# A change to a kernel

A Trainium2 kernel in Tile for eight cores. Each change is traced through the code before it is run; then its result is given, and at the end why.

## The inputs

From the reference program:

~~~python
kernel_name = 'mk_adaln_ffn_d1_seqx_r2_b68b1d'
~~~

The reference program's inputs, by name, type and shape, before any split over the cores:

~~~text
x: bfloat16 [8, 1024, 512]
cond_1024: bfloat16 [8, 512]
L0_cond_base_layer: bfloat16 [512, 512]
L0_cond_w1: bfloat16 [512, 512]
L0_cond_b1: bfloat16 [512]
L0_cond_w2: bfloat16 [512, 8192]
L0_cond_b2: bfloat16 [8192]
L0_cond_ln_g: bfloat16 [512]
L0_cond_ln_b: bfloat16 [512]
L0_ffn_weight: bfloat16 [512, 512]
L0_ffn_bias: bfloat16 [512]
~~~

## The kernel

This version passes the check below.

~~~python
import concourse.bass as bass
from concourse import mybir
from concourse.libnrt import CoreAddress, get_dma_mask_from_physical, logical_to_physical_core_id
from concourse.masks import make_identity
F32 = mybir.dt.float32
BF16 = mybir.dt.bfloat16
ALU = mybir.AluOpType
ACT = mybir.ActivationFunctionType
AX = mybir.AxisListType
ENG = mybir.EngineType
P = 128
T = 1024
D = 512
NB = 8
TB = T // P
DC = D // P
RANK = 8
HS = D // NB
AB = 2 * DC * RANK
LN_EPS = 1e-5
FP8_MAX = 448.0
C20 = float(2**20)
MAGIC = 1.5 * 2**14
CORES = ("core_a", "core_b", "hbm")
GROUPS = [list(range(8))]
NWARM = 5
NM = 2 * DC + 1
AMAX_FLOOR = max(1e-12, FP8_MAX / FP8_MAX)
def input_shard_spec():
    return {
        "x": (CORES, None, None),
        "L0_cond_w1": (None, CORES),
        "L0_cond_b1": (CORES,),
        "L0_cond_w2": (CORES, None),
        "L0_ffn_weight": (CORES, None),
    }
def kernel(tc, ins, outs):
    nc = tc.nc
    out = outs[0]
    x, cond = ins["x"], ins["cond_1024"]
    base, w1, b1 = ins["L0_cond_base_layer"], ins["L0_cond_w1"], ins["L0_cond_b1"]
    w2, b2 = ins["L0_cond_w2"], ins["L0_cond_b2"]
    ln_g, ln_b = ins["L0_cond_ln_g"], ins["L0_cond_ln_b"]
    wt, bias = ins["L0_ffn_weight"], ins["L0_ffn_bias"]
    pe, dve, act, pool, sp = nc.tensor, nc.vector, nc.scalar, nc.gpsimd, nc.sync
    with tc.sbuf_pool(name="sb", bufs=1) as sb, tc.psum_pool(name="ps", bufs=8) as ps:
        def S(shape, dt, name):
            return sb.tile(shape, dt, name=name, tag=name)
        def PS(shape, dt=F32):
            return ps.tile(shape, dt, name="ps", tag="ps")
        cond_s = S([NB, D], BF16, "cond_s")
        g_s = S([P, DC], BF16, "g_s")
        lb_s = S([P, DC], BF16, "lb_s")
        b1_s = S([1, HS], BF16, "b1_s")
        bias_b = S([P, D], BF16, "bias_b")
        w1_s = S([P, DC, HS], BF16, "w1_s")
        w2_s = S([P, DC, 2, D], BF16, "w2_s")
        base_s = S([P, DC, D], BF16, "base_s")
        x_s = S([P, TB, D], BF16, "x_s")
        w_s = S([HS, D], BF16, "w_s")
        ab_recv = S([P, D * 2], BF16, "ab_recv")
        b2_s = S([P, 2, DC, RANK], BF16, "b2_s")
        wm_recv = S([P, NB + 1], F32, "wm_recv")
        am_recv = S([P, NM * NB + 1], F32, "am_recv")
        wq_recv = S([P, NB, DC, HS], BF16, "wq_recv")
        y_out = S([P, TB, D], BF16, "y_out")
        gath = S([P, NB - 1, TB, D], BF16, "gath")
        with tc.collective(
            replica_groups=GROUPS,
            shared_outs=[ab_recv[:], wm_recv[:, 0:NB], am_recv[:, 0:NM * NB], wq_recv[:], gath[:]],
            sems=4 + TB + 5,
        ) as cc, tc.manual_schedule(engines={ENG.PE, ENG.DVE, ENG.Activation, ENG.Pool, ENG.SP}):
            sem_ab, sem_wm, sem_wq, sem_am, *sem_g = cc.sems
            xr = x[0, :, :].rearrange("(p t) d -> p t d", p=P)
            def load_w2(i):
                for h in range(2):
                    sp.dma_start(out=w2_s[h * HS:(h + 1) * HS, :, i, :],
                                 in_=w2[:, :].rearrange("p (h c i f) -> p h c i f", h=2, c=DC, i=2)[:, h, :, i, :])
            baser = base[:, :].rearrange("(c p) o -> p c o", p=P)
            sp.dma_start(out=x_s[:, 0:2, :], in_=xr[:, 0:2, :])
            act.dma_start(out=cond_s[:], in_=cond[:, :])
            sp.dma_start(out=x_s[:, 2:4, :], in_=xr[:, 2:4, :])
            sp.dma_start(out=base_s[:, :, 0:256], in_=baser[:, :, 0:256])
            gl = S([1, 1], F32, "gl")
            dve.memset(gl[:], 0.0)
            act.activation(gl[:], gl[:], ACT.Gelu)
            act.dma_start(out=w1_s[:], in_=w1[:, :].rearrange("(p c) i -> p c i", p=P))
            act.dma_start(out=g_s[:], in_=ln_g[:].rearrange("(p c) -> p c", p=P))
            act.dma_start(out=lb_s[:], in_=ln_b[:].rearrange("(p c) -> p c", p=P))
            sp.dma_start(out=base_s[:, :, 256:512], in_=baser[:, :, 256:512])
            sp.dma_start(out=w_s[:], in_=wt[:, :])
            sp.dma_start(out=b1_s[:], in_=b1[:].rearrange("(a o) -> a o", a=1))
            load_w2(0)
            load_w2(1)
            sp.dma_start(out=x_s[:, 4:6, :], in_=xr[:, 4:6, :])
            sp.dma_start(out=x_s[:, 6:8, :], in_=xr[:, 6:8, :])
            sp.dma_start(out=b2_s[:].rearrange("p h c r -> p (h c) r"),
                         in_=b2[:].rearrange("(h p r) -> p h r", p=P, r=RANK))
            zeros = S([P, D], BF16, "zeros")
            ident = S([P, P], BF16, "ident")
            ident_f = S([P, P], F32, "ident_f")
            nhalf = S([NB, 1], F32, "nhalf")
            ones_row = S([1, P], BF16, "ones_row")
            hT2 = S([P, 32], BF16, "hT2")
            sel = S([P, 2 * NB], BF16, "sel")
            apad = S([P, DC, 32], BF16, "apad")
            bpad = S([P, DC, DC, 32], BF16, "bpad")
            dve.memset(zeros[:], 0.0)
            make_identity(nc, ident_f[:])
            def warm(n):
                junk = PS([P, D])
                for _ in range(n):
                    pe.matmul(junk[:], lhsT=zeros[:, 0:P], rhs=zeros[:], start=True, stop=True)
            warm(NWARM)
            dve.tensor_copy(ident[:], ident_f[:])
            dve.memset(nhalf[:], -0.5)
            dve.memset(ones_row[:], 1.0)
            dve.memset(hT2[:], 0.0)
            dve.tensor_reduce(sel[:], ident[:].rearrange("p (s j) -> p j s", s=NB), AX.X, ALU.max)
            dve.memset(wm_recv[:, NB:NB + 1], 1e-12)
            dve.memset(am_recv[:, NM * NB:NM * NB + 1], AMAX_FLOOR)
            dve.memset(apad[:], 0.0)
            dve.memset(bpad[:], 0.0)
            xT = S([P, DC, TB, P], BF16, "xT")
            xp = {}
            def transpose_x(t, c):
                if c // 2 not in xp:
                    xp[c // 2] = PS([P, 2, 4, P], BF16)
                pe.transpose(xp[c // 2][:, c % 2, t - 4, :], x_s[:, t, c * P:(c + 1) * P], ident[:])
            def evac_x(c, eng):
                dst, src = xT[:, c, 4:8, :], xp[c // 2][:, c % 2, :, :]
                if eng is act:
                    act.copy(dst, src)
                else:
                    eng.tensor_copy(dst, src)
            st = S([NB, 6], F32, "st")
            mv = S([NB, 2], F32, "mv")
            rstd = S([NB, 1], F32, "rstd")
            ae = S([NB, P, DC], BF16, "ae")
            dve.bn_stats(st[:], cond_s[:])
            dve.bn_aggr(mv[:], st[:])
            dve.tensor_scalar(mv[:, 1:2], mv[:, 1:2], LN_EPS, None, ALU.add)
            pool.tensor_tensor(rstd[:], mv[:, 1:2], nhalf[:], ALU.pow)
            w1d = S([P, DC, 2, HS], BF16, "w1d")
            pool.tensor_copy(w1d[:], w1_s[:].unsqueeze(2).to_broadcast([P, DC, 2, HS]))
            b1d = S([1, 2, HS], BF16, "b1d")
            pool.tensor_copy(b1d[:], b1_s[:].unsqueeze(1).to_broadcast([1, 2, HS]))
            x0p = {}
            for g in range(2):
                for cp in range(2):
                    tp = x0p[g, cp] = PS([P, 2, 2, P], BF16)
                    for c in range(2):
                        for t in range(2):
                            pe.transpose(tp[:, c, t, :], x_s[:, 2 * g + t, (2 * cp + c) * P:(2 * cp + c + 1) * P], ident[:])
            def evac_x0(g, cp, eng):
                dst = xT[:, 2 * cp:2 * cp + 2, 2 * g:2 * g + 2, :].rearrange("p c t j -> p c (t j)")
                src = x0p[g, cp][:].rearrange("p c t j -> p c (t j)")
                if eng is act:
                    act.copy(dst, src)
                else:
                    eng.tensor_copy(dst, src)
            evac_x0(0, 0, act)
            evac_x0(0, 1, act)
            evac_x0(1, 0, dve)
            evac_x0(1, 1, act)
            def diag(c):
                blk = base_s[:, c, c * P:(c + 1) * P]
                dve.tensor_tensor(blk, blk, ident[:], ALU.add)
            diag(0)
            dve.tensor_scalar(ae[:].rearrange("b p c -> b (p c)"), cond_s[:], mv[:, 0:1], rstd[:],
                              ALU.subtract, ALU.mult)
            diag(1)
            yT = S([P, DC, TB, P], F32, "yT")
            ym = S([P, NM], F32, "ym")
            acc = {}
            def gemm(half, k, part=slice(0, DC)):
                if part.start in (None, 0):
                    acc[half, k] = PS([P, D])
                order = (1, 0, 2, 3) if half == 0 and k == 0 else (2, 0, 3, 1) if half else [(k + 1 + i) % DC for i in range(DC)]
                for i, c in list(enumerate(order))[part]:
                    pe.matmul(acc[half, k][:], lhsT=base_s[:, c, k * P:(k + 1) * P],
                              rhs=xT[:, c, half * 4:half * 4 + 4, :], start=(i == 0), stop=False)
            gemm(0, 0)
            aeT_p = PS([P, DC, NB], BF16)
            for c in range(DC):
                pe.transpose(aeT_p[:, c, :], ae[:, :, c], ident[:NB, :NB])
            aeT = S([P, DC, NB], BF16, "aeT")
            aeg = S([P, DC, NB], F32, "aeg")
            dve.tensor_tensor(aeg[:], aeT_p[:], g_s[:].unsqueeze(2).to_broadcast([P, DC, NB]), ALU.mult)
            dve.tensor_tensor(aeT[:], aeg[:], lb_s[:].unsqueeze(2).to_broadcast([P, DC, NB]), ALU.add)
            diag(2)
            diag(3)
            wT_p = PS([P, DC, HS], BF16)
            for k in range(DC):
                pe.transpose(wT_p[:, k, :], w_s[:, k * P:(k + 1) * P], ident[:HS, :HS])
            wT = S([P, DC * HS], BF16, "wT")
            wm = S([P, 1], F32, "wm")
            dve.tensor_copy(wT[:], wT_p[:].rearrange("p c o -> p (c o)"))
            dve.tensor_reduce(wm[:], wT[:], AX.X, ALU.max, apply_absolute_value=True)
            inc_wm = cc.remote_dma_broadcast_einops(wm_recv[:, 0:NB], wm[:], remote_sem=sem_wm,
                                                    repeat="R p f -> S p (R f)")
            cc.wait_inc(sem_wm, inc_wm, acquire=[wm_recv[:, 0:NB]])
            gemm(0, 1)
            h_p = PS([P, NB])
            pe.matmul(h_p[:], lhsT=b1d[:].rearrange("a h i -> a (h i)"), rhs=ones_row[:, 0:NB], start=True, stop=False)
            for c in range(DC):
                pe.matmul(h_p[:], lhsT=w1d[:, c, :, :].rearrange("p h i -> p (h i)"), rhs=aeT[:, c, :],
                          start=False, stop=(c == DC - 1))
            for h in range(2):
                act.activation(hT2[h * HS:(h + 1) * HS, h * NB:(h + 1) * NB], h_p[h * HS:(h + 1) * HS, :], ACT.Gelu)
            xb = S([P, TB, D], F32, "xb")
            ab_send = S([P, 2 * D], BF16, "ab_send")
            def make_ab(i):
                for q, eng in enumerate((act, dve)):
                    ab_p = PS([P, D // 2])
                    for c in range(DC):
                        pe.matmul(ab_p[32 * c:32 * c + 32, :], lhsT=hT2[:], rhs=w2_s[:, c, i, 256 * q:256 * q + 256],
                                  start=True, stop=True)
                    dst = ab_send[:, i * D + 256 * q:i * D + 256 * q + 256]
                    if eng is act:
                        act.copy(dst, ab_p[:])
                    else:
                        eng.tensor_copy(dst, ab_p[:])
            def gmax(recv, name):
                m = S([P, 1], F32, name + "_m")
                dve.tensor_reduce(m[:], recv, AX.X, ALU.max)
                tr = PS([P, P])
                pe.transpose(tr[:], m[:].to_broadcast([P, P]), ident_f[:])
                return tr
            gemm(0, 2)
            make_ab(0)
            gemm(0, 3, slice(0, 1))
            make_ab(1)
            gemm(0, 3, slice(1, DC))
            inc_ab = cc.remote_dma_broadcast_einops(ab_recv[:], ab_send[:], remote_sem=sem_ab,
                                                    rearrange="R (g S) f -> S (R g) f")
            cc.wait_inc(sem_ab, inc_ab, acquire=[ab_recv[:]])
            for t0 in (4, 6):
                for c in range(DC):
                    for t in (t0, t0 + 1):
                        transpose_x(t, c)
            evac_x(0, act)
            evac_x(1, act)
            wm_m = S([P, 1], F32, "w_m")
            dve.tensor_reduce(wm_m[:], wm_recv[:], AX.X, ALU.max)
            evac_x(2, dve)
            evac_x(3, dve)
            act.dma_start(out=bias_b[:], in_=bias[:].unsqueeze(0).to_broadcast([P, D]))
            ws = PS([P, 2, P])
            pe.transpose(ws[:, 0, :], wm_m[:].to_broadcast([P, P]), ident_f[:])
            gemm(1, 0, slice(0, 2))
            sum_p = ws[:, 1, :].rearrange("p (r c h) -> p r c h", r=RANK, c=DC)
            for r in range(RANK):
                pe.matmul(ws[:, 1, 16 * r:16 * r + 16], lhsT=ab_recv[:, r::RANK], rhs=sel[:], start=True, stop=True)
            gemm(1, 0, slice(2, DC))
            wsc = S([P, 1], F32, "w_s")
            wsn = S([P, 1], F32, "w_n")
            wg = S([P, 1], F32, "w_g")
            wq_mine = S([P, DC * HS], BF16, "wq_mine")
            wdl = S([P, DC * HS], F32, "wdl")
            dve.tensor_reduce(wg[:], ws[:, 0, :], AX.X, ALU.max)
            dve.reciprocal(wg[:], wg[:])
            dve.tensor_scalar(wsc[:], wg[:], FP8_MAX, FP8_MAX, ALU.mult, ALU.min)
            dve.tensor_tensor(apad[:, :, 0:RANK], sum_p[:, :, :, 0].rearrange("p r c -> p c r"), b2_s[:, 0, :, :], ALU.add)
            bsum = S([P, DC, RANK], BF16, "bsum")
            dve.tensor_tensor(bsum[:], sum_p[:, :, :, 1].rearrange("p r c -> p c r"), b2_s[:, 1, :, :], ALU.add)
            dve.tensor_scalar(wsn[:], wsc[:], -C20, None, ALU.mult)
            dve.tensor_copy(bpad[:, :, :, 0:RANK], bsum[:].unsqueeze(2).to_broadcast([P, DC, DC, RANK]))
            wsc448 = S([P, 1], F32, "w_s448")
            pool.tensor_scalar(wsc448[:], wsc[:], FP8_MAX, None, ALU.mult)
            dve.tensor_scalar(wdl[:], wT[:], wsc[:], C20 + 1.0, ALU.mult, ALU.mult)
            dve.scalar_tensor_tensor(wq_mine[:], wT[:], wsn[:], wdl[:], ALU.mult, ALU.add)
            u = [S([P, 4 * P], BF16, f"u{h}") for h in range(2)]
            u_p = []
            for half in range(2):
                up = PS([P, 4 * P])
                u_p.append(up)
                for c in range(DC):
                    pe.matmul(up[32 * c:32 * c + 32, :], lhsT=apad[:, c, :], rhs=xT[:, c, half * 4:half * 4 + 4, :],
                              start=True, stop=True)
                act.copy(u[half][:], up[:])
                if half == 0:
                    bt_p = PS([P, DC, P], BF16)
                    for k in range(DC):
                        pe.transpose(bt_p[:, k, :], bpad[:, k, :, :].rearrange("p c r -> p (c r)"), ident[:])
                    gemm(1, 1, slice(0, 2))
                    bt = S([P, DC, P], BF16, "bt")
                    dve.tensor_copy(bt[:], bt_p[:])
                    dve.tensor_scalar(wq_mine[:], wq_mine[:], MAGIC, MAGIC, ALU.add, ALU.subtract)
                    dve.tensor_scalar(wq_mine[:], wq_mine[:], FP8_MAX, -FP8_MAX, ALU.min, ALU.max)
                    inc_wq = cc.remote_dma_broadcast_einops(wq_recv[:].rearrange("p s k o -> p s (k o)"), wq_mine[:],
                                                            remote_sem=sem_wq, repeat="R p f -> S p R f")
                    for t in range(6):
                        pool.tensor_tensor(xb[:, t, :], x_s[:, t, :], bias_b[:], ALU.add)
            def correct(half, k):
                a = acc[half, k]
                pe.matmul(a[:], lhsT=bt[:, k, :], rhs=u[half][:], start=False, stop=True)
                dve.tensor_reduce(ym[:, half * 4 + k:half * 4 + k + 1], a[:], AX.X, ALU.max, apply_absolute_value=True)
                act.mul(yT[:, k, half * 4:half * 4 + 4, :].rearrange("p t j -> p (t j)"), a[:], FP8_MAX)
            for k in range(DC):
                correct(0, k)
                if k >= 2:
                    gemm(1, 1, slice(k, k + 1))
            correct(1, 0)
            correct(1, 1)
            gemm(1, 2)
            correct(1, 2)
            for h in range(2):
                t0 = 4 + 2 * h
                a = PS([P, 2 * P])
                for c in range(DC):
                    pe.matmul(a[:], lhsT=base_s[:, c, 3 * P:4 * P], rhs=xT[:, c, t0:t0 + 2, :], start=(c == 0), stop=False)
                pe.matmul(a[:], lhsT=bt[:, 3, :], rhs=u[1][:, 256 * h:256 * h + 256], start=False, stop=True)
                dve.tensor_reduce(ym[:, 7 + h:8 + h], a[:], AX.X, ALU.max, apply_absolute_value=True)
                act.mul(yT[:, 3, t0:t0 + 2, :].rearrange("p t j -> p (t j)"), a[:], FP8_MAX)
            warm(5)
            inc_am = cc.remote_dma_broadcast_einops(am_recv[:, 0:NM * NB], ym[:], remote_sem=sem_am,
                                                    repeat="R p f -> S p (R f)")
            cc.wait_inc(sem_am, inc_am, acquire=[am_recv[:, 0:NM * NB]])
            cc.wait_inc(sem_wq, inc_wq, acquire=[wq_recv[:]])
            for t in range(6, TB):
                pool.tensor_tensor(xb[:, t, :], x_s[:, t, :], bias_b[:], ALU.add)
            ytr = gmax(am_recv[:], "y")
            warm(7)
            yg = S([P, 1], F32, "y_g")
            ysc = S([P, 1], F32, "y_s")
            ysn = S([P, 1], F32, "y_n")
            dve.tensor_reduce(yg[:], ytr[:], AX.X, ALU.max)
            dve.reciprocal(ysc[:], yg[:])
            s2 = S([P, 1], F32, "s2")
            def ybuf(dt, name, bufs=3):
                return sb.tile([P, DC, P], dt, name=name, tag=name, bufs=bufs)
            def dl_dve(t, dl, ks):
                dve.tensor_scalar(dl[:, ks, :], yT[:, ks, t, :], ysc[:], C20 + 1.0, ALU.mult, ALU.mult)
            def dl_act(t, dl, ks):
                xs = ybuf(F32, "xs")
                act.activation(xs[:, ks, :], yT[:, ks, t, :], ACT.Copy, scale=ysc[:])
                act.activation(dl[:, ks, :], xs[:, ks, :], ACT.Copy, scale=C20 + 1.0)
            def q_a(t, dl, qt, ks):
                dve.scalar_tensor_tensor(qt[:, ks, :], yT[:, ks, t, :], ysn[:], dl[:, ks, :], ALU.mult, ALU.add)
            def q_b(qt, ks):
                dve.tensor_scalar(qt[:, ks, :], qt[:, ks, :], MAGIC, MAGIC, ALU.add, ALU.subtract)
            def q_c(qt, qT, ks):
                dve.tensor_scalar(qT[:, ks, :], qt[:, ks, :], FP8_MAX, -FP8_MAX, ALU.min, ALU.max)
            def ffn(qT):
                ops = [PS([P, D // 2]) for _ in range(2)]
                for h in range(2):
                    for k in range(DC):
                        pe.matmul(ops[h][:], lhsT=qT[:, k, :], rhs=wq_recv[:, 4 * h:4 * h + 4, k, :],
                                  start=(k == 0), stop=(k == DC - 1))
                return ops
            ALL, KA, KB = slice(0, DC), slice(0, DC - 1), slice(DC - 1, DC)
            dl, qt, qT = ybuf(F32, "dl"), ybuf(BF16, "qt"), ybuf(BF16, "qT")
            dl_dve(0, dl, KA)
            dl_act(0, dl, KB)
            dve.tensor_scalar(ysn[:], ysc[:], -C20, None, ALU.mult)
            dve.tensor_tensor(s2[:], ysc[:], wsc448[:], ALU.mult)
            q_a(0, dl, qt, KA)
            q_a(0, dl, qt, KB)
            q_b(qt, KA)
            q_b(qt, KB)
            q_c(qt, qT, KA)
            q_c(qt, qT, KB)
            dve.reciprocal(s2[:], s2[:])
            def epilogue(t, op, o0, o1):
                dve.scalar_tensor_tensor(y_out[:, t, o0:o1], op[:], s2[:], xb[:, t, o0:o1], ALU.mult, ALU.add)
            def quant_a(t):
                dl, qt = ybuf(F32, "dl"), ybuf(BF16, "qt")
                dl_act(t, dl, ALL)
                q_a(t, dl, qt, ALL)
                return qt
            pieces = []
            ops = ffn(qT)
            for t in range(1, TB + 1):
                for h in range(2):
                    epilogue(t - 1, ops[h], 256 * h, 256 * h + 256)
                    if t == 1 and h == 0:
                        qt = quant_a(1)
                    elif t < TB and h == (t == 1):
                        q_b(qt, ALL)
                    if t < TB and h:
                        qT = ybuf(BF16, "qT")
                        q_c(qt, qT, ALL)
                    if t == 1 and h == 0:
                        pieces += [(0, slice(0, P // 2), 0, 256), (0, slice(P // 2, P), 0, 256)]
                    elif t <= 4:
                        pieces.append((t - 1, slice(0, P), 256 * h, 256 * h + 256))
                    elif h:
                        pieces.append((t - 1, slice(0, P), 0, D))
                if t < 4:
                    warm(4 - t)
                if t < TB:
                    ops = ffn(qT)
                    if t < TB - 1:
                        qt = quant_a(t + 1)
            for arm in tc.SwitchCoreId(engines=[ENG.Pool, ENG.SP], n=128):
                r = arm.logical % 8
                root = arm.logical - r
                dst = logical_to_physical_core_id(root, 0)
                if r:
                    me = logical_to_physical_core_id(arm.logical, 0)
                    to = CoreAddress.from_physical(dst)
                    mask = get_dma_mask_from_physical(me, dst)
                    for i, (t, js, o0, o1) in enumerate(pieces):
                        cc.remote_dma(gath[js, r - 1, t, o0:o1], y_out[js, t, o0:o1], remote_sem=sem_g[i],
                                      pid=to.pnc, routing_id=to.rid, dma_engine_mask=mask)
                else:
                    orr = out[:, :, :].rearrange("b (p t) d -> p b t d", p=P)
                    n = sum(bin(get_dma_mask_from_physical(logical_to_physical_core_id(arm.logical + b, 0), dst)).count("1")
                            for b in range(1, NB))
                    for t in range(TB):
                        pool.dma_start(out=orr[:, 0, t, :], in_=y_out[:, t, :])
                    for i, (t, js, o0, o1) in enumerate(pieces):
                        cc.wait_inc(sem_g[i], n, acquire=[gath[js, :, t, o0:o1]])
                        sp.dma_start(out=orr[js, 1:NB, t, o0:o1], in_=gath[js, :, t, o0:o1])
~~~

## The check

Each version is built for the chip and then run in the instruction-level simulator with its race detector on. The run must end, and the outputs must be finite and agree with the reference within bounds. A version can fail by a data race, a semaphore race, a deadlock, NaN or inf, wrong values, a read of memory that it has not written, or a refusal by the build. The simulator fills memory that was never written with NaN and refuses most reads of bytes that still belong to an earlier tile. Tile gives a tile its slot at its first write; tiles of one tag take their slots in the order in which the code first writes them, while other ready work may be reordered; a deadlock over slots is found when the kernel is built. The race detector takes semaphore waits and drains, with what follows from them, as order. Queue order serves between TensorE's matmuls and transposes, except in the row-tile case below; on another engine it does not order a compute instruction's write after an earlier compute instruction's read, whatever the distance. It also counts as data races, when nothing orders them, two engines on one PSUM bank and 32-partition quadrant, reads included; two matmuls from different row tiles of one tiling mode into one bank and quadrant; and two Pool instructions in which different Q7 cores both read or both write the same 16 partitions, the cores being counted from each operand's start partition. A wait on an engine's compute instruction covers its earlier compute instructions. Most reads of SBUF or PSUM bytes last written under another tensor's name are refused, padding included.

## Change 1, to the kernel above

~~~diff
--- before.py
+++ after.py
@@ -96,6 +96,7 @@
             sp.dma_start(out=x_s[:, 6:8, :], in_=xr[:, 6:8, :])
             sp.dma_start(out=b2_s[:].rearrange("p h c r -> p (h c) r"),
                          in_=b2[:].rearrange("(h p r) -> p h r", p=P, r=RANK))
+            sp.dma_start(out=bias_b[:], in_=bias[:].unsqueeze(0).to_broadcast([P, D]))
             zeros = S([P, D], BF16, "zeros")
             ident = S([P, P], BF16, "ident")
             ident_f = S([P, P], F32, "ident_f")
@@ -231,7 +232,7 @@
             make_ab(0)
             gemm(0, 3, slice(0, 1))
             make_ab(1)
-            gemm(0, 3, slice(1, DC))
+            gemm(0, 3, slice(1, 2))
             inc_ab = cc.remote_dma_broadcast_einops(ab_recv[:], ab_send[:], remote_sem=sem_ab,
                                                     rearrange="R (g S) f -> S (R g) f")
             cc.wait_inc(sem_ab, inc_ab, acquire=[ab_recv[:]])
@@ -239,15 +240,20 @@
                 for c in range(DC):
                     for t in (t0, t0 + 1):
                         transpose_x(t, c)
+                gemm(0, 3, slice(t0 // 2, t0 // 2 + 1))
             evac_x(0, act)
             evac_x(1, act)
             wm_m = S([P, 1], F32, "w_m")
             dve.tensor_reduce(wm_m[:], wm_recv[:], AX.X, ALU.max)
             evac_x(2, dve)
             evac_x(3, dve)
-            act.dma_start(out=bias_b[:], in_=bias[:].unsqueeze(0).to_broadcast([P, D]))
+            def add_bias(t0, t1):
+                for t in range(t0, t1):
+                    pool.tensor_tensor(xb[:, t, :], x_s[:, t, :], bias_b[:], ALU.add)
             ws = PS([P, 2, P])
             pe.transpose(ws[:, 0, :], wm_m[:].to_broadcast([P, P]), ident_f[:])
+            wg = S([P, 1], F32, "w_g")
+            dve.tensor_reduce(wg[:], ws[:, 0, :], AX.X, ALU.max)
             gemm(1, 0, slice(0, 2))
             sum_p = ws[:, 1, :].rearrange("p (r c h) -> p r c h", r=RANK, c=DC)
             for r in range(RANK):
@@ -255,17 +261,16 @@
             gemm(1, 0, slice(2, DC))
             wsc = S([P, 1], F32, "w_s")
             wsn = S([P, 1], F32, "w_n")
-            wg = S([P, 1], F32, "w_g")
             wq_mine = S([P, DC * HS], BF16, "wq_mine")
             wdl = S([P, DC * HS], F32, "wdl")
-            dve.tensor_reduce(wg[:], ws[:, 0, :], AX.X, ALU.max)
-            dve.reciprocal(wg[:], wg[:])
-            dve.tensor_scalar(wsc[:], wg[:], FP8_MAX, FP8_MAX, ALU.mult, ALU.min)
             dve.tensor_tensor(apad[:, :, 0:RANK], sum_p[:, :, :, 0].rearrange("p r c -> p c r"), b2_s[:, 0, :, :], ALU.add)
             bsum = S([P, DC, RANK], BF16, "bsum")
             dve.tensor_tensor(bsum[:], sum_p[:, :, :, 1].rearrange("p r c -> p c r"), b2_s[:, 1, :, :], ALU.add)
+            dve.reciprocal(wg[:], wg[:])
+            dve.tensor_copy(bpad[:, :, :, 0:RANK], bsum[:].unsqueeze(2).to_broadcast([P, DC, DC, RANK]))
+            dve.tensor_scalar(wsc[:], wg[:], FP8_MAX, FP8_MAX, ALU.mult, ALU.min)
             dve.tensor_scalar(wsn[:], wsc[:], -C20, None, ALU.mult)
-            dve.tensor_copy(bpad[:, :, :, 0:RANK], bsum[:].unsqueeze(2).to_broadcast([P, DC, DC, RANK]))
+            add_bias(0, 3)
             wsc448 = S([P, 1], F32, "w_s448")
             pool.tensor_scalar(wsc448[:], wsc[:], FP8_MAX, None, ALU.mult)
             dve.tensor_scalar(wdl[:], wT[:], wsc[:], C20 + 1.0, ALU.mult, ALU.mult)
@@ -290,18 +295,28 @@
                     dve.tensor_scalar(wq_mine[:], wq_mine[:], FP8_MAX, -FP8_MAX, ALU.min, ALU.max)
                     inc_wq = cc.remote_dma_broadcast_einops(wq_recv[:].rearrange("p s k o -> p s (k o)"), wq_mine[:],
                                                             remote_sem=sem_wq, repeat="R p f -> S p R f")
-                    for t in range(6):
-                        pool.tensor_tensor(xb[:, t, :], x_s[:, t, :], bias_b[:], ALU.add)
             def correct(half, k):
                 a = acc[half, k]
                 pe.matmul(a[:], lhsT=bt[:, k, :], rhs=u[half][:], start=False, stop=True)
-                dve.tensor_reduce(ym[:, half * 4 + k:half * 4 + k + 1], a[:], AX.X, ALU.max, apply_absolute_value=True)
-                act.mul(yT[:, k, half * 4:half * 4 + 4, :].rearrange("p t j -> p (t j)"), a[:], FP8_MAX)
+                m = ym[:, half * 4 + k:half * 4 + k + 1]
+                y = yT[:, k, half * 4:half * 4 + 4, :].rearrange("p t j -> p (t j)")
+                if half == 0 and k < 2:
+                    act.mul(y, a[:], FP8_MAX)
+                    if k == 1:
+                        pool.tensor_tensor(y01[:], yT[:, 0, 0:4, :].rearrange("p t j -> p (t j)"), y, ALU.abs_max)
+                    add_bias(3 + k, 4 + k)
+                else:
+                    dve.tensor_reduce(m, a[:], AX.X, ALU.max, apply_absolute_value=True)
+                    act.mul(y, a[:], FP8_MAX)
+            y01 = S([P, 4 * P], F32, "y01")
             for k in range(DC):
                 correct(0, k)
                 if k >= 2:
                     gemm(1, 1, slice(k, k + 1))
             correct(1, 0)
+            dve.tensor_reduce(ym[:, 0:1], y01[:], AX.X, ALU.max)
+            pool.tensor_scalar(ym[:, 0:1], ym[:, 0:1], 1.0 / FP8_MAX, None, ALU.mult)
+            dve.memset(ym[:, 1:2], 0.0)
             correct(1, 1)
             gemm(1, 2)
             correct(1, 2)
@@ -318,8 +333,7 @@
                                                     repeat="R p f -> S p (R f)")
             cc.wait_inc(sem_am, inc_am, acquire=[am_recv[:, 0:NM * NB]])
             cc.wait_inc(sem_wq, inc_wq, acquire=[wq_recv[:]])
-            for t in range(6, TB):
-                pool.tensor_tensor(xb[:, t, :], x_s[:, t, :], bias_b[:], ALU.add)
+            add_bias(5, TB)
             ytr = gmax(am_recv[:], "y")
             warm(7)
             yg = S([P, 1], F32, "y_g")
~~~

### Trace

1. Hunks in order.
 - The `bias_b` load moves from the ACT queue, after the x evacuations, to the SP queue, after the `b2_s` load.
 - `gemm(0, 3, slice(1, DC))` is cut into `slice(1, 2)` and one slice per trip of the `t0` loop. It touches `acc[0, 3]`.
 - `add_bias(t0, t1)` is defined. It writes `xb` from `x_s` and `bias_b` on Pool.
 - `wg` and its reduce of `ws[:, 0, :]` move ahead of the `sum_p` matmuls, in the same bank.
 - The DVE order of `wg`, `wsc`, `bpad` and `wsn` changes, and `add_bias(0, 3)` enters on Pool.
 - The six-trip `xb` loop in the wq block goes.
 - `correct` takes another path for half 0, k < 2, with new tile `y01`, a Pool `abs_max`, and later writes of `ym[:, 0:1]` and `ym[:, 1:2]`.
 - The last `xb` loop becomes `add_bias(5, TB)`.

2. `bias_b`: does anything read it before its write, or is it written twice? The only writer is now `sp.dma_start(out=bias_b[:], ...)`, and the readers are in `add_bias`, all traced later. The operands are those of the ACT form, with no cast, and SP and ACT are both HWDGE. The tile has its own tag, with nothing earlier in its slot. The load-to-Pool dependency is on a Tile tensor, so Tile makes its wait.

3. `gemm(0, 3)`: is each K chunk accumulated once? For half 0, k=3 the order is [(4+i)%4] = 0, 1, 2, 3. The slices are (0,1), (1,2), then t0=4 gives (2,3) and t0=6 gives (3,4). Only i=0 has `start=True`, and only `slice(0, 1)` makes a new PSUM tile, since the other starts are 1, 2 and 3. `base_s` and `xT[:, c, 0:4]` were complete earlier. The interleaved transposes write `xp[0]` and `xp[1]`, which are separate live tiles and so separate banks; a bit clear there cannot reach `acc[0, 3]`. The sum is whole before `correct(0, 3)`.

4. PSUM slots: can the eight-slot tag lock? The sequence of first writes is unchanged, as no `PS` call was added or moved past another. At `acc[1, 0]` the live tiles are `acc[0,0..3]`, `xp[0]`, `xp[1]`, `ws` and itself: eight. `up` for half 0 needs an `xp`, freed by ACT copies 0 and 1 or DVE copies 2 and 3, all earlier on their queues. `bt_p` takes the other. `acc[1, 1]` needs `ws` or the first `up`; `ws` ends with the `wg` reduce and the two `sum_p` reads, which precede `apad`'s use on PE anyway. The second `up` follows `act.copy(u[0])` or the `bt` copy. `acc[1, 2]` can take the one slot still left of those of `ws`, the first `up` and `bt_p`; the `acc[0, k]` releases for k = 0, 1 now need only the PE and ACT. No cycle appears.

5. `ws`: does the early DVE read of `ws[:, 0, :]` collide with PE writes to `ws[:, 1, ...]`? Both halves share one 1 KiB part of one bank, and the reduce is traced between the transpose and the matmuls. The Trainium skill's PSUM page makes any two engines on one bank and quadrant collide, whatever the address. Tile tracks same-bank pairs of two engines within a tensor, so the first `sum_p` matmul waits for the reduce. That reduce waits only for the `ws` transpose, which needs `wm_m`; DVE has ahead of it `evac_x(2)` and `evac_x(3)`, whose transposes are earlier on PE. The later `start=True` matmuls clear bits, not data, and `wg` has already been read. The order holds.

6. DVE reorder: `wg` reduce, `apad`, `bsum`, reciprocal, `bpad` copy, `wsc`, `wsn`, then `wdl`. Each value is written before it is read: `bpad` needs `bsum`, `wsc` needs the reciprocal, `wsn` needs `wsc`, and `wsc448` on Pool needs `wsc`. Waits are made by Tile. The arithmetic is unchanged.

7. `xb` cover: `add_bias(0, 3)` gives 0, 1, 2; `correct(0, 0)` gives (3, 4); `correct(0, 1)` gives (4, 5); `add_bias(5, 8)` gives 5, 6, 7. All eight once, before the epilogues. All operands start at partition 0, so each Q7 core keeps its own 16 partitions and no two cores meet on the same ones. Operands are in SBUF, as Pool needs.

8. `correct(0, 0)`: matmul, then `act.mul` to `yT[:, 0, 0:4, :]`, then the bias add. `y01` is a closure name: is it bound at the call? `y01 = S(...)` stands before `for k in range(DC)`, so it is bound. At `correct(0, 1)` ACT writes `yT[:, 1, 0:4, :]`, then Pool reads both blocks, each [128, 512] fp32, into `y01` [128, 512]. Both reads follow ACT writes under the name `yT`. Shapes agree, and memory is SBUF. Whether Pool's `tensor_tensor` takes `ALU.abs_max` the Trainium skill does not say; the kernel already uses `ALU.pow` there. It leaves some doubt over a refusal.

9. `ym`: are nine columns written before the broadcast? Column 0: reduce of `y01`, then in-place Pool scale. Column 1: memset 0. Columns 2, 3: half 0. Columns 4, 5, 6: half 1. Columns 7, 8: the split k=3. All come before `inc_am`, which reads `ym[:]`. Column 0 goes DVE, Pool, then the send, each a tracked dependency on the same tensor. The plain `ALU.max` over `y01` needs non-negative values; `abs_max` taken as max(|a|, |b|) gives them. Column 1 as zero cannot win, since `am_recv` also holds the floor of 1.0.

10. Value: column 0 is fl(fl(448·a) · fl(1/448)). 448 is 7·2^6, so its reciprocal is inexact, and the amax may move by about an ulp or two of fp32. Is that enough to fail? `ysc` then moves by about 1e-7 relative, altering a quantised value only where a product sits that near a rounding boundary, and the top element is clipped by `FP8_MAX`. The maximum is taken over all columns and cores, identically on every core, so scale and inverse scale stay consistent. Such rare one-step flips lie far below a visible error unless the bounds are exact; the bounds themselves are not printed.

11. Queue check for a hang: DVE's `y01` reduce follows `correct(1, 0)` and waits on Pool, which has ahead of it `add_bias(0, 3)`, `wsc448`, `add_bias(3, 4)` and perhaps the wq send. Those need SP loads, `wsc` and `wq_mine`, all earlier on DVE. Pool's scale waits for that reduce; the later Pool work begins with the `inc_am` broadcast and `add_bias(5, TB)`. No wait points forward. Semaphore waits and increments of the collective are untouched.

12. Space: `y01` adds 2 KiB per partition. The large tiles come to about 150 KiB (`gath` 56, `yT` 16, `xb` 16, the `ybuf` rings 18, the rest small), far from 208.

13. Weighing: no certain fault was found. The riskiest new access is the DVE read of `ws[:, 0, :]` in the bank that the `sum_p` matmuls write, closed by Tile's same-bank tracking and `dve.tensor_reduce(wg[:], ws[:, 0, :], ...)` standing ahead of them. Remaining doubt sits with `abs_max` on Pool, first as a refusal, then as a changed value. The forecast is a pass.

Verdict before the run: it passes the check (chance of passing: 82 in 100).

### Result

The version was refused by the build.

~~~text
AssertionError: tensor_tensor on nc.gpsimd: abs_max with in0 dt.float32, in1 dt.float32 and out dt.float32 has no Pool-engine datapath: with a floating-point out the Pool engine runs only pow, or add, subtract and mult on floating-point inputs (neuron-cc: NCC_IBIR766 "the Pool engine only supports pow/add/subtract/mult for float TensorTensor", or NCC_IXCG966 / NCC_IXCG083 when in0 is a 32- or 64-bit integer); use nc.vector.tensor_tensor
~~~

## Why change 1 failed

Another version passed the same check. Against the failing version (the hunks that bear on the fault; one other is left out):

~~~diff
--- before.py
+++ after.py
@@ -298,25 +298,13 @@
             def correct(half, k):
                 a = acc[half, k]
                 pe.matmul(a[:], lhsT=bt[:, k, :], rhs=u[half][:], start=False, stop=True)
-                m = ym[:, half * 4 + k:half * 4 + k + 1]
-                y = yT[:, k, half * 4:half * 4 + 4, :].rearrange("p t j -> p (t j)")
-                if half == 0 and k < 2:
-                    act.mul(y, a[:], FP8_MAX)
-                    if k == 1:
-                        pool.tensor_tensor(y01[:], yT[:, 0, 0:4, :].rearrange("p t j -> p (t j)"), y, ALU.abs_max)
-                    add_bias(3 + k, 4 + k)
-                else:
-                    dve.tensor_reduce(m, a[:], AX.X, ALU.max, apply_absolute_value=True)
-                    act.mul(y, a[:], FP8_MAX)
-            y01 = S([P, 4 * P], F32, "y01")
+                dve.tensor_reduce(ym[:, half * 4 + k:half * 4 + k + 1], a[:], AX.X, ALU.max, apply_absolute_value=True)
+                act.mul(yT[:, k, half * 4:half * 4 + 4, :].rearrange("p t j -> p (t j)"), a[:], FP8_MAX)
             for k in range(DC):
                 correct(0, k)
                 if k >= 2:
                     gemm(1, 1, slice(k, k + 1))
             correct(1, 0)
-            dve.tensor_reduce(ym[:, 0:1], y01[:], AX.X, ALU.max)
-            pool.tensor_scalar(ym[:, 0:1], ym[:, 0:1], 1.0 / FP8_MAX, None, ALU.mult)
-            dve.memset(ym[:, 1:2], 0.0)
             correct(1, 1)
             gemm(1, 2)
             correct(1, 2)
@@ -328,6 +316,7 @@
                 pe.matmul(a[:], lhsT=bt[:, 3, :], rhs=u[1][:, 256 * h:256 * h + 256], start=False, stop=True)
                 dve.tensor_reduce(ym[:, 7 + h:8 + h], a[:], AX.X, ALU.max, apply_absolute_value=True)
                 act.mul(yT[:, 3, t0:t0 + 2, :].rearrange("p t j -> p (t j)"), a[:], FP8_MAX)
+            add_bias(3, 5)
             warm(5)
             inc_am = cc.remote_dma_broadcast_einops(am_recv[:, 0:NM * NB], ym[:], remote_sem=sem_am,
                                                     repeat="R p f -> S p (R f)")
~~~

The build stops at `pool.tensor_tensor(y01[:], yT[:, 0, 0:4, :].rearrange("p t j -> p (t j)"), y, ALU.abs_max)`, reached in `correct(0, 1)`. `y01` and `yT` are both declared `F32`, so in0, in1 and out are all float32, as the message prints. The deciding rule comes from the message: with a floating-point output, a Pool `tensor_tensor` runs only pow, or add, subtract and mult on floating-point inputs. `abs_max` is none of these, whatever the shapes or the order of events.

The kernel's other Pool `tensor_tensor` calls stay inside that list: `ALU.pow` for `rstd` and `ALU.add` for `xb`.

The first printed hunk of the repair removes the `abs_max` call, `y01`, and the three lines that filled `ym[:, 0:1]` from `y01` and `ym[:, 1:2]` with zero. It returns all of `correct` to `dve.tensor_reduce(..., ALU.max, apply_absolute_value=True)` straight from the PSUM accumulator. That cures the fault, since the illegal instruction is gone and the maximum is computed on DVE. The second printed hunk adds `add_bias(3, 5)`, which restores blocks 3 and 4 of `xb` that the removed branch had written.

On a chip. The build refuses this version, so no program exists and nothing reaches a chip.

The trace in hindsight. Step 8 went wrong. It reached the exact line and the exact question, "Whether Pool's `tensor_tensor` takes `ALU.abs_max`", then leaned on "the kernel already uses `ALU.pow` there". One accepted operation says nothing about another. Step 13 then listed a refusal as remaining doubt and still forecast a pass.

The printed code showed that `abs_max` was the only new ALU operation on a Pool `tensor_tensor`, with `F32` on all three operands, while every passing use was pow or add. The code gave a warning and the checker's rule gave the decision.

Step 4's slot count holds, but its remark that both `sum_p` reads precede `apad`'s use on PE does not: the second read feeds `bsum`, which precedes only the use of `bpad` in the `bt_p` transposes. Those still come before `acc[1, 1]`, so the conclusion stands. Step 10's rounding worry belongs to a path that the repair removes, so the passing version does not have it.

To carry over. When a change puts an ALU operation on Pool that the passing kernel never used there, check that operation and its dtypes against the engine's own list; the build accepts only pow, add, subtract and mult for a floating-point Pool `tensor_tensor`.
